# A change to a kernel

A Trainium2 kernel in raw Bass. Each change is traced through the code before it is run; then its result is given, and at the end why.

## The inputs

From the reference program:

~~~python
kernel_name = 'mk_conv_preact_d1_conv_nchw384_946706'
_drawn_inputs = setup_inputs
def setup_inputs(seed: int = 0):
    np.random.seed(seed)
    _w = jnp.asarray
    def _rec_inputs():
        import jax
        import jax.numpy as jnp
        _gk = jax.random.key(seed)
        x = -4.65e-05 + 0.9999 * jax.random.normal(jax.random.fold_in(_gk, 1), (32, 384, 64, 64), jnp.float32)
        return x
    x = _rec_inputs()
    def _L0_conv_setup():
        import jax, jax.numpy as jnp
        from jax import lax
        import numpy as np
        H, W = (64, 64)
        K = 5
        SIGMA = 0.5
        CHAN_PER_POS = 8
        INIT_STRIDE = 16
        BATCH = 32
        def _num_offsets(h, w, s):
            ny = (h - s) // s * 2 + 1
            nx = (w - s) // s * 2 + 1
            return (ny, nx, ny * nx - 1)
        def _displace(x, off_int):
            _, _, _, h, w = x.shape
            def shift_one(xp, dxy):
                dx, dy = (dxy[0], dxy[1])
                ys = jnp.arange(h) - dy
                xs = jnp.arange(w) - dx
                ym = (ys >= 0) & (ys < h)
                xm = (xs >= 0) & (xs < w)
                ysc = jnp.clip(ys, 0, h - 1)
                xsc = jnp.clip(xs, 0, w - 1)
                out = xp[:, :, ysc][:, :, :, xsc]
                return out * (ym[:, None] & xm[None, :]).astype(xp.dtype)
            return jax.vmap(shift_one, in_axes=(1, 0), out_axes=1)(x, off_int)
        key = jax.random.key(seed)
        k1, k2 = jax.random.split(key)
        ny, nx, npos = _num_offsets(H, W, INIT_STRIDE)
        C = npos * CHAN_PER_POS
        x = jax.random.normal(k1, (BATCH, C, H, W), dtype=jnp.float32)
        offs = []
        for ih in range(-(ny // 2), ny // 2 + 1):
            for iw in range(-(nx // 2), nx // 2 + 1):
                if ih == 0 and iw == 0:
                    continue
                offs.append([iw * INIT_STRIDE, ih * INIT_STRIDE])
        offset = jnp.asarray(np.array(offs, dtype=np.float32))
        offset = offset + jax.random.uniform(k2, offset.shape, dtype=jnp.float32, minval=-0.4, maxval=0.4)
        return {'x': x, 'offset': offset}
    _L0_conv_all = _L0_conv_setup()
    _L0_conv_in = {k: v for k, v in _L0_conv_all.items() if k in ('offset', )}
    del _L0_conv_all
    return {
        "x": x,
        "L0_conv_offset": _L0_conv_in["offset"],
    }
def setup_inputs(seed=0):
    import zlib
    import numpy as np
    out = dict(_drawn_inputs(seed))
    spreads = {}
    factors = {}
    for name, (base, spread) in spreads.items():
        noise = np.random.default_rng([zlib.crc32(name.encode()), seed]).standard_normal(out[name].shape)
        drawn = base * np.exp(spread * noise) if base else spread * noise
        out[name] = jnp.asarray(drawn.astype(out[name].dtype))
    for name, factor in factors.items():
        out[name] = (out[name] * factor).astype(out[name].dtype)
    return out
~~~

## The kernel

This version passes the check below.

~~~python
import concourse.bass as bass
from concourse import mybir
from contextlib import ExitStack
F32 = mybir.dt.float32
I32 = mybir.dt.int32
ALU = mybir.AluOpType
ACT = mybir.ActivationFunctionType
AX = mybir.AxisListType
BATCH, CH, HW = 32, 384, 64
P = 128
POSITIONS = 48
B = 2
LANES = 4
R = 4
BLOCKS = HW // R
SUPER = 24
NSUPER = CH // SUPER
Q = SUPER // LANES
POS = 3
QP = Q // POS
GROUPS = 2
QG = Q // GROUPS
ROW = R * HW
STEP = Q * ROW
HALF = QG * ROW
CHUNK = 2 * ROW
CHUNKS = QG
STEPS = BATCH // B
TOTAL = NSUPER * STEPS
SLOTS = 16
PAIR = 2
LEAD = 2
AHEAD = PAIR * (LEAD + 2)
RING = 4
BEHIND = 2
KINDS = R + 1
TAPS = 5
EPS = 1e-5
ROUND = 12582912.0
FAR = 200.0
OUT = 1024.0
def displaced_conv(nc: bass.Bass, x: bass.AP, offset: bass.AP, out: bass.AP):
    def tiled(a):
        return a.rearrange("(m b) (s q a) (h r) w -> m b s (a h) q (r w)", b=B, s=NSUPER, q=Q, a=LANES, r=R)
    x_t, out_t = tiled(x), tiled(out)
    off_row = offset.rearrange("(o p) k -> o (p k)", o=1)
    with ExitStack() as ctx:
        def sb(name, shape, dt=F32):
            return ctx.enter_context(nc.sbuf_tensor(name, shape, dt))
        def sem(name):
            return ctx.enter_context(nc.semaphore(name))
        xin = sb("xin", [P, SLOTS, Q, ROW])
        norm = sb("norm", [P, 2, R, Q * HW])
        y = sb("y", [P, 2, POS, R, LANES, 32])
        stats = sb("stats", [P, RING, PAIR, CHUNKS, 3 * GROUPS])
        summands = sb("summands", [P, PAIR, CHUNKS, 3 * GROUPS])
        both = sb("both", [P, 2, PAIR * GROUPS, 3])
        mean_sq = sb("mean_sq", [P, 2, PAIR * GROUPS])
        minus_mean = sb("minus_mean", [P, 2, PAIR * GROUPS])
        inner = sb("inner", [P, 2, PAIR * GROUPS])
        spread = sb("spread", [P, 2, PAIR * GROUPS])
        var = sb("var", [P, 2, PAIR * GROUPS])
        rstd = sb("rstd", [P, 2, PAIR * GROUPS])
        bias = sb("bias", [P, 2, PAIR * GROUPS])
        mhalf = sb("mhalf", [P, PAIR * GROUPS])
        ones = sb("ones", [P, P])
        next_ay = sb("next_ay", [P, POS, R, P])
        ay = sb("ay", [P, POS, R, P])
        ax = sb("ax", [P, POS, HW])
        lane_i = sb("lane_i", [P, 1], I32)
        lane = sb("lane", [P, 1])
        half_lane = sb("half_lane", [P, 1])
        low_a = sb("low_a", [P, 1])
        low = sb("low", [P, 1])
        image = sb("image", [P, 1])
        same = sb("same", [P, B])
        back = sb("back", [P, 1])
        column_i = sb("column_i", [P, P // B, B], I32)
        column = sb("column", [P, P // B, B])
        grid_i = sb("grid_i", [P, KINDS, HW], I32)
        grid = sb("grid", [P, KINDS, HW])
        src_i = sb("src_i", [P, KINDS], I32)
        src = sb("src", [P, KINDS])
        off = sb("off", [P, POSITIONS, 2])
        offc = sb("offc", [P, POSITIONS, 2])
        rnd_a = sb("rnd_a", [P, POSITIONS, 2])
        rnd = sb("rnd", [P, POSITIONS, 2])
        sub = sb("sub", [P, POSITIONS, 2])
        tap = sb("tap", [P, TAPS, POSITIONS * 2])
        tap_sq = sb("tap_sq", [P, TAPS, POSITIONS * 2])
        tap_e = sb("tap_e", [P, TAPS, POSITIONS * 2])
        tap_sum = sb("tap_sum", [P, POSITIONS, 2])
        tap_inv = sb("tap_inv", [P, POSITIONS, 2])
        shift5 = sb("shift5", [P, POSITIONS, KINDS])
        sub5 = sb("sub5", [P, POSITIONS, KINDS])
        gain = sb("gain", [P, POSITIONS])
        place5 = sb("place5", [P, POSITIONS, KINDS])
        ok_lo = sb("ok_lo", [P, POSITIONS, KINDS])
        ok_hi = sb("ok_hi", [P, POSITIONS, KINDS])
        valid5 = sb("valid5", [P, POSITIONS, KINDS])
        far5 = sb("far5", [P, POSITIONS, KINDS])
        place = sb("place", [P, POSITIONS, KINDS])
        t_int = sb("t_int", [P, POS, KINDS, HW])
        t_full = sb("t_full", [P, POS, KINDS, HW])
        t_isq = sb("t_isq", [P, POS, KINDS, HW])
        t_fsq = sb("t_fsq", [P, POS, KINDS, HW])
        t_exp = sb("t_exp", [P, POS, KINDS, HW])
        t_msk = sb("t_msk", [P, POS, KINDS, HW])
        next_ax = sb("next_ax", [P, POS, HW])
        ps = ctx.enter_context(nc.psum_tensor("ps", [P, 2, LANES, 512], F32))
        SUMS = slice(POS * P, POS * P + PAIR * GROUPS * 9)
        loaded = [sem(f"loaded{i}") for i in range(SLOTS)]
        stored = [sem(f"stored{i}") for i in range(SLOTS)]
        off_loaded = sem("off_loaded")
        bn_done = sem("bn_done")
        summands_free = sem("summands_free")
        copied = sem("copied")
        first_summands = sem("first_summands")
        summands_ready = sem("summands_ready")
        stat_summed = sem("stat_summed")
        first_sums = sem("first_sums")
        sums_ready = sem("sums_ready")
        small = sem("small")
        coef_ready = sem("coef_ready")
        norm0_ready = sem("norm0_ready")
        norm1_ready = sem("norm1_ready")
        norm1_free = sem("norm1_free")
        y_done = sem("y_done")
        y_ready = sem("y_ready")
        x_started = sem("x_started")
        x_done = sem("x_done")
        result0_ready = sem("result0_ready")
        result1_ready = sem("result1_ready")
        consts = sem("consts")
        filled = sem("filled")
        shifts = sem("shifts")
        prep = sem("prep")
        taps_sq = sem("taps_sq")
        taps_exp = sem("taps_exp")
        dist_ready = sem("dist_ready")
        sq_ready = sem("sq_ready")
        exp_ready = sem("exp_ready")
        made = sem("made")
        next_ax_ready = sem("next_ax_ready")
        next_ay_ready = sem("next_ay_ready")
        mats_ready = [sem(f"mats{k}_ready") for k in range(POS)]
        ax_ready = sem("ax_ready")
        block = ctx.enter_context(nc.Block())
        SMALLS = 6
        ADDS = 2
        PAIRS = TOTAL // PAIR
        SPARE = 1
        IOTAS = 2 * LANES + 1 + LANES + 2 * 2
        FILLS = 2
        def run(step):
            def superblock(c, head=False, tail=False):
                for s in range(STEPS):
                    step(c, s, head, tail)
            superblock(0, head=True)
            with nc_engine[0].Fori(1, NSUPER - 1) as c:
                superblock(c)
            superblock(NSUPER - 1, tail=True)
        nc_engine = [None]
        @block.sync
        def _(sync):
            sync.dma_start(off[:, :, :], off_row.to_broadcast([P, 2 * POSITIONS])).then_inc(off_loaded, 16)
            def load(c, s):
                for b in range(B):
                    sync.dma_start(xin[b:P:B, s], x_t[s, b, c]).then_inc(loaded[s], 16)
            for s in range(SLOTS):
                load(0, s)
            with sync.Fori(1, NSUPER) as c:
                for s in range(SLOTS):
                    sync.wait_ge(stored[s], 16 * B * c)
                    load(c, s)
            for s in range(SLOTS):
                sync.wait_ge(stored[s], 16 * B * NSUPER)
        @block.gpsimd
        def _(pool):
            nc_engine[0] = pool
            for a in range(LANES):
                rows = slice(32 * a, 32 * a + 32)
                pool.iota(grid_i[rows, 0:R, :], pattern=[[1, R], [-1, R], [-R, BLOCKS]], base=0,
                          channel_multiplier=R // B).then_inc(consts, 1)
                pool.iota(src_i[rows, 0:R], pattern=[[1, R]], base=0, channel_multiplier=R // B).then_inc(consts, 1)
                pool.iota(lane_i[rows], pattern=[[0, 1]], base=0, channel_multiplier=1).then_inc(consts, 1)
            pool.wait_ge(consts, 3 * LANES)
            pool.iota(column_i[:], pattern=[[0, P // B], [1, B]], base=0, channel_multiplier=0).then_inc(consts, 1)
            pool.wait_ge(consts, 3 * LANES + 1)
            for q in range(QP):
                rows = slice(64 * q, 64 * q + 64)
                pool.iota(grid_i[rows, R:KINDS, :], pattern=[[0, 1], [-1, HW]], base=0,
                          channel_multiplier=1).then_inc(consts, 1)
                pool.iota(src_i[rows, R:KINDS], pattern=[[0, 1]], base=0, channel_multiplier=1).then_inc(consts, 1)
            pool.wait_ge(consts, IOTAS)
            pool.memset(mhalf[:, :], -0.5).then_inc(filled, 1)
            def whole_distances(c):
                if c is 0:
                    pool.wait_ge(shifts, 1)
                else:
                    pool.wait_ge(made, c)
                pool.tensor_tensor(t_int[:], grid[:, None, :, :].to_broadcast([P, POS, KINDS, HW]),
                                   place[:, bass.ds(POS * c, POS), :].unsqueeze(3).to_broadcast([P, POS, KINDS, HW]),
                                   ALU.add).then_inc(dist_ready, 1)
            def full_distances(c):
                pool.wait_ge(dist_ready, 2 * c + 1)
                pool.tensor_tensor(t_full[:], t_int[:],
                                   sub5[:, bass.ds(POS * c, POS), :].unsqueeze(3).to_broadcast([P, POS, KINDS, HW]),
                                   ALU.add).then_inc(dist_ready, 1)
            def column_matrices(c):
                pool.wait_ge(made, c + 1)
                if c is not 0:
                    pool.wait_ge(ax_ready, STEPS * c)
                pool.tensor_tensor(next_ax[:], t_msk[:, :, R, :],
                                   gain[:, bass.ds(POS * c, POS)].unsqueeze(2).to_broadcast([P, POS, HW]),
                                   ALU.mult).then_inc(next_ax_ready, 1)
            def make_summands(pair, j, early=False):
                pool.wait_ge(bn_done, PAIR * CHUNKS * (pair + 1))
                if pair is not 0:
                    pool.wait_ge(stat_summed, pair)
                pool.sem_inc(summands_free, 1)
                source = stats[:, j].rearrange("p t n (g f) -> p (t n g) f", f=3)
                target = summands[:].rearrange("p t n (g f) -> p (t n g) f", f=3)
                pool.tensor_scalar(target[:, :, 1:3], source[:, :, 1:3], 1.0, 0.0, ALU.mult, ALU.add).then_inc(copied, 1)
                pool.wait_ge(copied, pair + 1)
                ready = pool.tensor_tensor(target[:, :, 0:1], source[:, :, 1:2], source[:, :, 1:2], ALU.mult)
                if early:
                    ready.then_inc(first_summands, 1)
                else:
                    ready.then_inc(summands_ready, PAIR)
            def coefficients(pair, v, early=False, used=True):
                mean = both[:, v, :, 1]
                if early:
                    pool.wait_ge(first_sums, pair + 1)
                else:
                    pool.wait_ge(sums_ready, PAIR * (pair - 1))
                if used:
                    pool.wait_ge(norm0_ready, PAIR * (pair - 1))
                    pool.wait_ge(norm1_ready, PAIR * (pair - 1))
                pool.tensor_tensor(mean_sq[:, v], mean, mean, ALU.mult).then_inc(small, 1)
                pool.tensor_scalar(minus_mean[:, v], mean, -1.0, 0.0, ALU.mult, ALU.add).then_inc(small, 1)
                pool.tensor_scalar(inner[:, v], both[:, v, :, 2], 2.0 / CHUNK, EPS, ALU.mult,
                                   ALU.add).then_inc(small, 1)
                pool.wait_ge(small, SMALLS * pair + 3)
                pool.tensor_tensor(spread[:, v], inner[:, v], both[:, v, :, 0], ALU.add).then_inc(small, 1)
                pool.wait_ge(small, SMALLS * pair + 4)
                pool.tensor_tensor(var[:, v], spread[:, v], mean_sq[:, v], ALU.subtract).then_inc(small, 1)
                pool.wait_ge(small, SMALLS * pair + 5)
                pool.tensor_tensor(rstd[:, v], var[:, v], mhalf[:, :], ALU.pow).then_inc(small, 1)
                pool.wait_ge(small, SMALLS * pair + 6)
                pool.tensor_tensor(bias[:, v], minus_mean[:, v], rstd[:, v], ALU.mult).then_inc(coef_ready, 1)
            def normalise(t, s, pair, first=False):
                pool.wait_ge(coef_ready, pair + 1)
                if not first:
                    pool.wait_ge(y_done, t - 1)
                pool.sem_inc(norm1_free, 1)
                cv, col = s // PAIR % 2, GROUPS * (s % PAIR) + 1
                cols = slice(QG * HW, 2 * QG * HW)
                pool.tensor_scalar(norm[:, s % 2, :, cols].rearrange("p r (q w) -> p q r w", w=HW),
                                   xin[:, s, QG:].rearrange("p q (r w) -> p q r w", w=HW),
                                   rstd[:, cv, col:col + 1], bias[:, cv, col:col + 1],
                                   ALU.mult, ALU.add).then_inc(norm1_ready, 1)
            whole_distances(0)
            full_distances(0)
            make_summands(0, 0, early=True)
            coefficients(0, 0, early=True, used=False)
            for s in range(PAIR):
                normalise(s, s, 0, first=True)
            column_matrices(0)
            make_summands(1, 1, early=True)
            coefficients(1, 1, early=True, used=False)
            def step(c, s, head, tail):
                t, p = STEPS * c + s, STEPS // PAIR * c + s // PAIR
                if not (tail and s + PAIR >= STEPS):
                    normalise(t + PAIR, (s + PAIR) % STEPS, STEPS // PAIR * c + (s + PAIR) // PAIR)
                if not (tail and s // PAIR + LEAD >= STEPS // PAIR):
                    if s % PAIR == 0:
                        make_summands(p + LEAD, (s // PAIR + LEAD) % RING)
                    else:
                        coefficients(p + LEAD, (s // PAIR + LEAD) % 2)
                if not tail:
                    if s == 3:
                        whole_distances(c + 1)
                    if s == 5:
                        full_distances(c + 1)
                    if s == 12:
                        column_matrices(c + 1)
            run(step)
        @block.vector
        def _(dve):
            nc_engine[0] = dve
            n = [0]
            def own(ins):
                n[0] += 1
                ins.then_inc(prep, 1)
            def settle():
                dve.wait_ge(prep, n[0])
            def tsc(o, i, s1, s2, op0, op1):
                own(nc.vector.tensor_scalar(o, i, s1, s2, op0, op1))
            def shift_and_fraction():
                dve.wait_ge(consts, IOTAS)
                own(nc.vector.tensor_copy(lane[:], lane_i[:]))
                own(nc.vector.tensor_copy(column[:], column_i[:]))
                own(nc.vector.tensor_copy(grid[:], grid_i[:]))
                own(nc.vector.tensor_copy(src[:], src_i[:]))
                settle()
                tsc(half_lane[:], lane[:], 0.5, -0.25, ALU.mult, ALU.add)
                settle()
                tsc(low_a[:], half_lane[:], ROUND, 0.0, ALU.add, ALU.add)
                settle()
                tsc(low[:], low_a[:], -ROUND, 0.0, ALU.add, ALU.add)
                settle()
                own(nc.vector.scalar_tensor_tensor(out=image[:], in0=low[:], scalar=-2.0, in1=lane[:],
                                                   op0=ALU.mult, op1=ALU.add))
                settle()
                own(nc.vector.tensor_copy(same[:, 1:2], image[:]))
                tsc(same[:, 0:1], image[:], -1.0, 1.0, ALU.mult, ALU.add)
                tsc(back[:], image[:], -float(R // B), 0.0, ALU.mult, ALU.add)
                settle()
                nc.vector.tensor_scalar(ones[:].rearrange("p (n b) -> p n b", b=B), column[:], image[:, 0:1],
                                        1.0 / (CHUNKS * P // B), ALU.is_equal, ALU.mult).then_inc(filled, 1)
                tsc(grid[:, 0:R], grid[:, 0:R], back[:, 0:1], 0.0, ALU.add, ALU.add)
                tsc(src[:, 0:R], src[:, 0:R], back[:, 0:1], 0.0, ALU.add, ALU.add)
                dve.wait_ge(off_loaded, 16)
                tsc(offc[:], off[:], FAR, -FAR, ALU.min, ALU.max)
                settle()
                tsc(rnd_a[:], offc[:], ROUND, 0.0, ALU.add, ALU.add)
                settle()
                tsc(rnd[:], rnd_a[:], -ROUND, 0.0, ALU.add, ALU.add)
                settle()
                own(nc.vector.tensor_tensor(sub[:], offc[:], rnd[:], ALU.subtract))
                for kind in range(KINDS):
                    own(nc.vector.tensor_copy(shift5[:, :, kind], rnd[:, :, 1 if kind < R else 0]))
                settle()
                for kind in range(KINDS):
                    own(nc.vector.tensor_copy(sub5[:, :, kind], sub[:, :, 1 if kind < R else 0]))
                for k in range(TAPS):
                    tsc(tap[:, k, :], sub[:].rearrange("p n k -> p (n k)"), float(k - TAPS // 2), 0.0, ALU.add, ALU.add)
                own(nc.vector.tensor_tensor(place5[:], shift5[:],
                                            src[:, None, :].to_broadcast([P, POSITIONS, KINDS]), ALU.add))
                settle()
                nc.vector.engine_nop().then_inc(taps_sq, 1)
                tsc(ok_lo[:], place5[:], 0.0, 0.0, ALU.is_ge, ALU.add)
                tsc(ok_hi[:], place5[:], float(HW - 1), 0.0, ALU.is_le, ALU.add)
                settle()
                own(nc.vector.tensor_tensor(valid5[:], ok_lo[:], ok_hi[:], ALU.mult))
                settle()
                tsc(far5[:], valid5[:], -OUT, OUT, ALU.mult, ALU.add)
                settle()
                own(nc.vector.tensor_tensor(place[:], shift5[:], far5[:], ALU.add))
                settle()
                nc.vector.engine_nop().then_inc(shifts, 1)
            def gain_sums():
                dve.wait_ge(taps_exp, 1)
                own(nc.vector.tensor_reduce(tap_sum[:].rearrange("p n k -> p (n k)"),
                                            tap_e[:].rearrange("p t m -> p m t"), AX.X, ALU.add))
            def all_gains():
                settle()
                own(nc.vector.reciprocal(tap_inv[:], tap_sum[:]))
                settle()
                own(nc.vector.tensor_tensor(gain[:], tap_inv[:, :, 0], tap_inv[:, :, 1], ALU.mult))
                settle()
            def values(c):
                dve.wait_ge(exp_ready, c + 1)
                if c is not 0:
                    dve.wait_ge(next_ax_ready, c)
                    dve.wait_ge(next_ay_ready, B * c)
                nc.vector.scalar_tensor_tensor(out=t_msk[:].rearrange("p a k w -> p (a k w)"),
                                               in0=t_isq[:].rearrange("p a k w -> p (a k w)"), scalar=4.0,
                                               in1=t_exp[:].rearrange("p a k w -> p (a k w)"),
                                               op0=ALU.is_le, op1=ALU.mult).then_inc(made, 1)
            def swap_rows(c):
                if c is not 0:
                    dve.wait_ge(y_done, STEPS * c)
                dve.wait_ge(next_ay_ready, B * (c + 1))
                for k in range(POS):
                    nc.vector.tensor_copy(ay[:, k], next_ay[:, k]).then_inc(mats_ready[k], STEPS)
            def swap_columns(c):
                dve.wait_ge(next_ax_ready, c + 1)
                if c is not 0:
                    dve.wait_ge(x_done, ADDS * STEPS * c)
                nc.vector.tensor_copy(ax[:], next_ax[:]).then_inc(ax_ready, STEPS)
            def statistics(c, s, n, pair=None):
                if n == 0:
                    dve.wait_ge(loaded[s], 16 * B * (c + 1))
                if pair is not None:
                    if isinstance(pair, int) and pair < RING + LEAD:
                        dve.wait_ge(first_summands, pair - RING + 1)
                    else:
                        dve.wait_ge(summands_ready, PAIR * (pair - RING + 1 - LEAD))
                nc.vector.bn_stats(stats[:, s // PAIR % RING, s % PAIR, n, :],
                                   xin[:, s].rearrange("p (g q) f -> p q f g", g=GROUPS)[:, n]).then_inc(bn_done, 1)
            def sums(pair, v, early=False, read=False):
                if read:
                    dve.wait_ge(coef_ready, pair - 1)
                dve.wait_ge(stat_summed, pair + 1)
                ready = nc.vector.tensor_reduce(
                    both[:, v].rearrange("p (t g) f -> p t (g f)", t=PAIR),
                    ps[:, 0, 3, SUMS].rearrange("p (t n e) -> p t e n", t=PAIR, n=CHUNKS), AX.X, ALU.add)
                if early:
                    ready.then_inc(first_sums, 1)
                else:
                    ready.then_inc(sums_ready, PAIR)
            def add_x(t, s, part):
                dve.wait_ge(x_done, ADDS * t + part + 1)
                if part == 0:
                    at = xin[:, s, 4:6, :]
                    nc.vector.tensor_tensor(at, ps[:, s % 2, 2:4, 0:ROW], at, ALU.add).then_inc(result0_ready, 1)
                else:
                    at = xin[:, s, 0:4, :].rearrange("p (k h) f -> p h k f", h=QP)
                    nc.vector.tensor_tensor(at, ps[:, s % 2, 0:2].rearrange("p h (k f) -> p h k f", k=2), at,
                                            ALU.add).then_inc(result1_ready, 1)
            def all_statistics(s):
                for part in range(CHUNKS):
                    statistics(0, s, part)
            shift_and_fraction()
            nc.vector.engine_nop().then_inc(result0_ready, SPARE)
            nc.vector.engine_nop().then_inc(result1_ready, SPARE)
            all_statistics(0)
            all_statistics(1)
            gain_sums()
            sums(0, 0, early=True)
            all_gains()
            values(0)
            all_statistics(2)
            all_statistics(3)
            swap_columns(0)
            swap_rows(0)
            sums(1, 1, early=True)
            for s in range(2 * PAIR, AHEAD):
                all_statistics(s)
            def step(c, s, head, tail):
                t, p = STEPS * c + s, STEPS // PAIR * c + s // PAIR
                if s == STEPS - PAIR and not tail:
                    swap_rows(c + 1)
                for part in range(ADDS):
                    add_x(t, s, part)
                if s % PAIR == 0:
                    if not (tail and s // PAIR + LEAD >= STEPS // PAIR):
                        sums(p + LEAD, (s // PAIR + LEAD) % 2, read=True)
                else:
                    if s == STEPS - 1 and not tail:
                        swap_columns(c + 1)
                    if not (tail and s + AHEAD >= STEPS):
                        for f in (s - 1 + AHEAD, s + AHEAD):
                            statistics(c + f // STEPS, f % STEPS, 0, p + AHEAD // PAIR if f % PAIR == 0 else None)
                            statistics(c + f // STEPS, f % STEPS, 1)
                            statistics(c + f // STEPS, f % STEPS, 2)
                    if s == 11 and not tail:
                        values(c + 1)
            run(step)
        @block.scalar
        def _(act):
            nc_engine[0] = act
            act.wait_ge(taps_sq, 1)
            nc.scalar.activation(tap_sq[:], tap[:], ACT.Square).then_inc(taps_sq, 1)
            act.wait_ge(taps_sq, 2)
            nc.scalar.activation(tap_e[:], tap_sq[:], ACT.Exp, scale=-2.0).then_inc(taps_exp, 1)
            def square(c, part):
                source, target = ((t_int, t_isq), (t_full, t_fsq))[part]
                act.wait_ge(dist_ready, 2 * c + part + 1)
                nc.scalar.activation(target[:], source[:], ACT.Square).then_inc(sq_ready, 1)
            def exponential(c):
                act.wait_ge(sq_ready, 2 * c + 2)
                nc.scalar.activation(t_exp[:], t_fsq[:], ACT.Exp, scale=-2.0).then_inc(exp_ready, 1)
            def fill_rows(c, part):
                if part == 0:
                    act.wait_ge(made, c + 1)
                    if c is not 0:
                        act.wait_ge(mats_ready[POS - 1], STEPS * c)
                nc.scalar.activation(next_ay[:].rearrange("p n r (m b) -> p n (r m) b", b=B)[:, :, :, part],
                                     t_msk[:, :, 0:R].rearrange("p n r m -> p n (r m)"), ACT.Identity,
                                     scale=same[:, part:part + 1]).then_inc(next_ay_ready, 1)
            def normalise(t, s, pair, first):
                act.wait_ge(coef_ready, pair + 1)
                if not first:
                    act.wait_ge(y_done, t - 1)
                cv, col = s // PAIR % 2, GROUPS * (s % PAIR)
                cols = slice(0, QG * HW)
                nc.scalar.activation(norm[:, s % 2, :, cols].rearrange("p r (q w) -> p q r w", w=HW),
                                     xin[:, s, 0:QG].rearrange("p q (r w) -> p q r w", w=HW),
                                     ACT.Identity, bias=bias[:, cv, col:col + 1],
                                     scale=rstd[:, cv, col:col + 1]).then_inc(norm0_ready, 1)
            def copy_y(t, v, first):
                act.wait_ge(y_done, t + 1)
                if not first:
                    act.wait_ge(x_done, ADDS * (t - 1))
                nc.scalar.activation(y[:, v].rearrange("p k r a m -> p a (k r) m"),
                                     ps[:, v, :, 0:POS * P].rearrange("p a (n m) -> p a n m", m=32),
                                     ACT.Copy).then_inc(y_ready, 1)
            square(0, 0)
            square(0, 1)
            exponential(0)
            act.wait_ge(filled, FILLS)
            for part in range(B):
                fill_rows(0, part)
            for s in range(PAIR):
                normalise(s, s, 0, True)
            def store(c, s, t):
                act.wait_ge(result0_ready, SPARE + t + 1)
                act.wait_ge(result1_ready, SPARE + t + 1)
                for b in range(B):
                    act.dma_start(out_t[s, b, c], xin[b:P:B, s]).then_inc(stored[s], 16)
            def step(c, s, head, tail):
                t = STEPS * c + s
                copy_y(t, s % 2, head and s <= 1)
                if s >= BEHIND:
                    store(c, s - BEHIND, t - BEHIND)
                elif not head:
                    store(c - 1, s - BEHIND + STEPS, t - BEHIND)
                if not (tail and s + PAIR >= STEPS):
                    normalise(t + PAIR, (s + PAIR) % STEPS, STEPS // PAIR * c + (s + PAIR) // PAIR, False)
                if not tail:
                    if s == 5:
                        square(c + 1, 0)
                    if s == 7:
                        square(c + 1, 1)
                    if s == 9:
                        exponential(c + 1)
                    if s == 13:
                        for part in range(B):
                            fill_rows(c + 1, part)
            run(step)
            for s in range(STEPS - BEHIND, STEPS):
                store(NSUPER - 1, s, TOTAL - STEPS + s)
        @block.tensor
        def _(pe):
            def sum_stats():
                nc.tensor.matmul(ps[:, 0, 3, SUMS], ones[:, :],
                                 summands[:].rearrange("p t n s -> p (t n s)"),
                                 start=True, stop=True).then_inc(stat_summed, 1)
            def y_product(k, v):
                for r in range(R):
                    for a in range(LANES):
                        rows = slice(32 * a, 32 * a + 32)
                        last = nc.tensor.matmul(ps[:, v, a, P * k:P * (k + 1)], norm[rows, v, r, P * k:P * (k + 1)],
                                                ay[rows, k, r, :], start=(r == 0), stop=(r == R - 1))
                if k == POS - 1:
                    last.then_inc(y_done, 1)
            def x_products(v):
                for k in (2, 0, 1):
                    for r in range(R):
                        for h, m in ((0, 0), (1, 0), (0, 1), (1, 1)):
                            rows, outs = slice(64 * h, 64 * h + 64), slice(64 * m, 64 * m + 64)
                            at = ROW * (k % 2) + HW * r
                            last = nc.tensor.matmul(ps[outs, v, 2 * (k // 2) + h, at:at + HW],
                                                    y[rows, v, k, r].rearrange("p a m -> p (a m)")[:, outs], ax[rows, k],
                                                    start=True, stop=True)
                    if k > 0:
                        last.then_inc(x_done, 1)
            def begin_even(number):
                pe.wait_ge(norm0_ready, number)
                pe.wait_ge(mats_ready[0], number)
                y_product(0, 0)
            def two_steps(one, more=True, last=False):
                two, three = one + 1, one + 2
                if not isinstance(one, int):
                    two, three = pe.snap(two), pe.snap(three)
                pe.wait_ge(norm1_ready, one)
                pe.wait_ge(mats_ready[1], one)
                y_product(1, 0)
                pe.wait_ge(mats_ready[2], one)
                y_product(2, 0)
                pe.wait_ge(result0_ready, one)
                pe.wait_ge(result1_ready, one)
                pe.wait_ge(norm0_ready, two)
                y_product(0, 1)
                pe.wait_ge(norm1_ready, two)
                y_product(1, 1)
                y_product(2, 1)
                pe.wait_ge(ax_ready, one)
                pe.wait_ge(y_ready, one)
                pe.sem_inc(x_started, 1)
                x_products(0)
                if more:
                    pe.wait_ge(summands_ready, one)
                    pe.wait_ge(result0_ready, two)
                    sum_stats()
                pe.wait_ge(y_ready, two)
                pe.sem_inc(x_started, 1)
                x_products(1)
                if not last:
                    pe.wait_ge(result0_ready, two)
                    pe.wait_ge(result1_ready, two)
                    if more:
                        pe.wait_ge(sums_ready, one)
                    begin_even(three)
            pe.wait_ge(filled, FILLS)
            pe.wait_ge(first_summands, 1)
            sum_stats()
            pe.wait_ge(first_sums, 1)
            pe.wait_ge(first_summands, 2)
            sum_stats()
            pe.wait_ge(first_sums, 2)
            begin_even(1)
            with pe.Fori(1, PAIR * (PAIRS - LEAD) + 1, PAIR) as one:
                two_steps(one)
            for p in range(PAIRS - LEAD, PAIRS):
                two_steps(PAIR * p + 1, more=False, last=p == PAIRS - 1)
_INS = ["x", "L0_conv_offset"]
def kernel(**inputs):
    import numpy as _np
    import concourse.bacc as _bacc
    from concourse import mybir as _mybir
    from concourse.bass_utils import run_bass_kernel_spmd as _run
    nc = _bacc.Bacc("TRN2", target_bir_lowering=False, num_devices=1)
    arrays, args = {}, []
    for name in _INS:
        a = _np.ascontiguousarray(inputs[name])
        arrays[f"in_{name}_dram"] = a
        args.append(nc.dram_tensor(f"in_{name}_dram", a.shape, _mybir.dt.from_np(a.dtype), kind="ExternalInput").ap())
    args.append(nc.dram_tensor("out_dram", (BATCH, CH, HW, HW), F32, kind="ExternalOutput").ap())
    displaced_conv(nc, *args)
    r = _run(nc, [arrays], core_ids=[0])
    return r.results[0]["out_dram"]
~~~

## The check

Each version is built for the chip and then run in the instruction-level simulator with its race detector on. The run must end, and the outputs must be finite and agree with the reference within bounds. A version can fail by a data race, a semaphore race, a deadlock, NaN or inf, wrong values, a read of memory that it has not written, or a refusal by the build. The simulator fills memory that was never written with NaN and refuses most reads of bytes that still belong to an earlier tile. The race detector takes semaphore waits and drains, with what follows from them, as order. Queue order serves between TensorE's matmuls and transposes, except in the row-tile case below; on another engine it does not order a compute instruction's write after an earlier compute instruction's read, whatever the distance. It also counts as data races, when nothing orders them, two engines on one PSUM bank and 32-partition quadrant, reads included; two matmuls from different row tiles of one tiling mode into one bank and quadrant; and two Pool instructions in which different Q7 cores both read or both write the same 16 partitions, the cores being counted from each operand's start partition. A wait on an engine's compute instruction covers its earlier compute instructions. Most reads of SBUF or PSUM bytes last written under another tensor's name are refused, padding included.

## Change 1, to the kernel above

~~~diff
--- before.py
+++ after.py
@@ -64,7 +64,6 @@
         bias = sb("bias", [P, 2, PAIR * GROUPS])
         mhalf = sb("mhalf", [P, PAIR * GROUPS])
         ones = sb("ones", [P, P])
-        next_ay = sb("next_ay", [P, POS, R, P])
         ay = sb("ay", [P, POS, R, P])
         ax = sb("ax", [P, POS, HW])
         lane_i = sb("lane_i", [P, 1], I32)
@@ -106,7 +105,6 @@
         t_fsq = sb("t_fsq", [P, POS, KINDS, HW])
         t_exp = sb("t_exp", [P, POS, KINDS, HW])
         t_msk = sb("t_msk", [P, POS, KINDS, HW])
-        next_ax = sb("next_ax", [P, POS, HW])
         ps = ctx.enter_context(nc.psum_tensor("ps", [P, 2, LANES, 512], F32))
         SUMS = slice(POS * P, POS * P + PAIR * GROUPS * 9)
         loaded = [sem(f"loaded{i}") for i in range(SLOTS)]
@@ -127,6 +125,7 @@
         norm1_free = sem("norm1_free")
         y_done = sem("y_done")
         y_ready = sem("y_ready")
+        last_lane_ready = sem("last_lane_ready")
         x_started = sem("x_started")
         x_done = sem("x_done")
         result0_ready = sem("result0_ready")
@@ -141,8 +140,6 @@
         sq_ready = sem("sq_ready")
         exp_ready = sem("exp_ready")
         made = sem("made")
-        next_ax_ready = sem("next_ax_ready")
-        next_ay_ready = sem("next_ay_ready")
         mats_ready = [sem(f"mats{k}_ready") for k in range(POS)]
         ax_ready = sem("ax_ready")
         block = ctx.enter_context(nc.Block())
@@ -210,10 +207,10 @@
             def column_matrices(c):
                 pool.wait_ge(made, c + 1)
                 if c is not 0:
-                    pool.wait_ge(ax_ready, STEPS * c)
-                pool.tensor_tensor(next_ax[:], t_msk[:, :, R, :],
+                    pool.wait_ge(x_done, ADDS * STEPS * c)
+                pool.tensor_tensor(ax[:], t_msk[:, :, R, :],
                                    gain[:, bass.ds(POS * c, POS)].unsqueeze(2).to_broadcast([P, POS, HW]),
-                                   ALU.mult).then_inc(next_ax_ready, 1)
+                                   ALU.mult).then_inc(ax_ready, STEPS)
             def make_summands(pair, j, early=False):
                 pool.wait_ge(bn_done, PAIR * CHUNKS * (pair + 1))
                 if pair is not 0:
@@ -269,23 +266,25 @@
             column_matrices(0)
             make_summands(1, 1, early=True)
             coefficients(1, 1, early=True, used=False)
+            make_summands(2, 2)
             def step(c, s, head, tail):
                 t, p = STEPS * c + s, STEPS // PAIR * c + s // PAIR
                 if not (tail and s + PAIR >= STEPS):
                     normalise(t + PAIR, (s + PAIR) % STEPS, STEPS // PAIR * c + (s + PAIR) // PAIR)
-                if not (tail and s // PAIR + LEAD >= STEPS // PAIR):
-                    if s % PAIR == 0:
-                        make_summands(p + LEAD, (s // PAIR + LEAD) % RING)
-                    else:
+                if s % PAIR == 1:
+                    if not (tail and s // PAIR + LEAD >= STEPS // PAIR):
                         coefficients(p + LEAD, (s // PAIR + LEAD) % 2)
+                    if not (tail and s // PAIR + LEAD + 1 >= STEPS // PAIR):
+                        make_summands(p + LEAD + 1, (s // PAIR + LEAD + 1) % RING)
                 if not tail:
                     if s == 3:
                         whole_distances(c + 1)
                     if s == 5:
                         full_distances(c + 1)
-                    if s == 12:
+                    if s == STEPS - 1:
                         column_matrices(c + 1)
             run(step)
+            pool.engine_nop().then_inc(summands_ready, PAIR * LEAD)
         @block.vector
         def _(dve):
             nc_engine[0] = dve
@@ -363,23 +362,12 @@
             def values(c):
                 dve.wait_ge(exp_ready, c + 1)
                 if c is not 0:
-                    dve.wait_ge(next_ax_ready, c)
-                    dve.wait_ge(next_ay_ready, B * c)
+                    dve.wait_ge(ax_ready, STEPS * c)
+                    dve.wait_ge(mats_ready[POS - 1], STEPS * c)
                 nc.vector.scalar_tensor_tensor(out=t_msk[:].rearrange("p a k w -> p (a k w)"),
                                                in0=t_isq[:].rearrange("p a k w -> p (a k w)"), scalar=4.0,
                                                in1=t_exp[:].rearrange("p a k w -> p (a k w)"),
                                                op0=ALU.is_le, op1=ALU.mult).then_inc(made, 1)
-            def swap_rows(c):
-                if c is not 0:
-                    dve.wait_ge(y_done, STEPS * c)
-                dve.wait_ge(next_ay_ready, B * (c + 1))
-                for k in range(POS):
-                    nc.vector.tensor_copy(ay[:, k], next_ay[:, k]).then_inc(mats_ready[k], STEPS)
-            def swap_columns(c):
-                dve.wait_ge(next_ax_ready, c + 1)
-                if c is not 0:
-                    dve.wait_ge(x_done, ADDS * STEPS * c)
-                nc.vector.tensor_copy(ax[:], next_ax[:]).then_inc(ax_ready, STEPS)
             def statistics(c, s, n, pair=None):
                 if n == 0:
                     dve.wait_ge(loaded[s], 16 * B * (c + 1))
@@ -390,17 +378,25 @@
                         dve.wait_ge(summands_ready, PAIR * (pair - RING + 1 - LEAD))
                 nc.vector.bn_stats(stats[:, s // PAIR % RING, s % PAIR, n, :],
                                    xin[:, s].rearrange("p (g q) f -> p q f g", g=GROUPS)[:, n]).then_inc(bn_done, 1)
-            def sums(pair, v, early=False, read=False):
+            def sums(pair, v, early=False, read=False, evicted=None):
                 if read:
                     dve.wait_ge(coef_ready, pair - 1)
                 dve.wait_ge(stat_summed, pair + 1)
+                if evicted is not None:
+                    dve.wait_ge(y_ready, evicted)
                 ready = nc.vector.tensor_reduce(
                     both[:, v].rearrange("p (t g) f -> p t (g f)", t=PAIR),
-                    ps[:, 0, 3, SUMS].rearrange("p (t n e) -> p t e n", t=PAIR, n=CHUNKS), AX.X, ALU.add)
+                    ps[:, pair if early else 0, :, SUMS].rearrange("p a (t n e) -> p t e a n", t=PAIR, n=CHUNKS),
+                    AX.XY, ALU.add)
                 if early:
                     ready.then_inc(first_sums, 1)
                 else:
                     ready.then_inc(sums_ready, PAIR)
+            def copy_last_lane(t):
+                dve.wait_ge(y_done, t + 1)
+                nc.vector.tensor_copy(y[:, 1].rearrange("p k r a m -> p a (k r) m")[:, LANES - 1],
+                                      ps[:, 1, LANES - 1, 0:POS * P].rearrange("p (n m) -> p n m", m=32)
+                                      ).then_inc(last_lane_ready, PAIR)
             def add_x(t, s, part):
                 dve.wait_ge(x_done, ADDS * t + part + 1)
                 if part == 0:
@@ -415,7 +411,6 @@
                     statistics(0, s, part)
             shift_and_fraction()
             nc.vector.engine_nop().then_inc(result0_ready, SPARE)
-            nc.vector.engine_nop().then_inc(result1_ready, SPARE)
             all_statistics(0)
             all_statistics(1)
             gain_sums()
@@ -424,28 +419,31 @@
             values(0)
             all_statistics(2)
             all_statistics(3)
-            swap_columns(0)
-            swap_rows(0)
             sums(1, 1, early=True)
-            for s in range(2 * PAIR, AHEAD):
-                all_statistics(s)
+            nc.vector.engine_nop().then_inc(result1_ready, SPARE)
+            def pair_statistics(c, s, p, reduced):
+                for f in (s, s + 1):
+                    for part in range(CHUNKS):
+                        if reduced and f > s and part == CHUNKS - 1:
+                            reduced()
+                        statistics(c + f // STEPS, f % STEPS, part, p if f == s and part == 0 else None)
+            pair_statistics(0, 4, None, None)
+            pair_statistics(0, 6, None, lambda: sums(LEAD, LEAD % 2, read=True, evicted=1))
             def step(c, s, head, tail):
                 t, p = STEPS * c + s, STEPS // PAIR * c + s // PAIR
-                if s == STEPS - PAIR and not tail:
-                    swap_rows(c + 1)
+                if s % PAIR == 0:
+                    copy_last_lane(t + 1)
                 for part in range(ADDS):
                     add_x(t, s, part)
-                if s % PAIR == 0:
-                    if not (tail and s // PAIR + LEAD >= STEPS // PAIR):
-                        sums(p + LEAD, (s // PAIR + LEAD) % 2, read=True)
-                else:
-                    if s == STEPS - 1 and not tail:
-                        swap_columns(c + 1)
+                if s % PAIR == 1:
+                    reduced = None
+                    if not (tail and s // PAIR + LEAD + 1 >= STEPS // PAIR):
+                        def reduced():
+                            sums(p + LEAD + 1, (s // PAIR + LEAD + 1) % 2, read=True, evicted=t + PAIR)
                     if not (tail and s + AHEAD >= STEPS):
-                        for f in (s - 1 + AHEAD, s + AHEAD):
-                            statistics(c + f // STEPS, f % STEPS, 0, p + AHEAD // PAIR if f % PAIR == 0 else None)
-                            statistics(c + f // STEPS, f % STEPS, 1)
-                            statistics(c + f // STEPS, f % STEPS, 2)
+                        pair_statistics(c, s - 1 + AHEAD, p + AHEAD // PAIR, reduced)
+                    elif reduced:
+                        reduced()
                     if s == 11 and not tail:
                         values(c + 1)
             run(step)
@@ -463,14 +461,14 @@
             def exponential(c):
                 act.wait_ge(sq_ready, 2 * c + 2)
                 nc.scalar.activation(t_exp[:], t_fsq[:], ACT.Exp, scale=-2.0).then_inc(exp_ready, 1)
-            def fill_rows(c, part):
-                if part == 0:
+            def fill_rows(c, k):
+                if k == 0:
                     act.wait_ge(made, c + 1)
-                    if c is not 0:
-                        act.wait_ge(mats_ready[POS - 1], STEPS * c)
-                nc.scalar.activation(next_ay[:].rearrange("p n r (m b) -> p n (r m) b", b=B)[:, :, :, part],
-                                     t_msk[:, :, 0:R].rearrange("p n r m -> p n (r m)"), ACT.Identity,
-                                     scale=same[:, part:part + 1]).then_inc(next_ay_ready, 1)
+                for part in range(B):
+                    filled_k = nc.scalar.activation(ay[:, k].rearrange("p r (m b) -> p (r m) b", b=B)[:, :, part],
+                                                    t_msk[:, k, 0:R].rearrange("p r m -> p (r m)"), ACT.Identity,
+                                                    scale=same[:, part:part + 1])
+                filled_k.then_inc(mats_ready[k], STEPS)
             def normalise(t, s, pair, first):
                 act.wait_ge(coef_ready, pair + 1)
                 if not first:
@@ -482,20 +480,22 @@
                                      ACT.Identity, bias=bias[:, cv, col:col + 1],
                                      scale=rstd[:, cv, col:col + 1]).then_inc(norm0_ready, 1)
             def copy_y(t, v, first):
+                lanes = LANES - v
                 act.wait_ge(y_done, t + 1)
                 if not first:
                     act.wait_ge(x_done, ADDS * (t - 1))
-                nc.scalar.activation(y[:, v].rearrange("p k r a m -> p a (k r) m"),
-                                     ps[:, v, :, 0:POS * P].rearrange("p a (n m) -> p a n m", m=32),
+                nc.scalar.activation(y[:, v].rearrange("p k r a m -> p a (k r) m")[:, 0:lanes],
+                                     ps[:, v, 0:lanes, 0:POS * P].rearrange("p a (n m) -> p a n m", m=32),
                                      ACT.Copy).then_inc(y_ready, 1)
             square(0, 0)
             square(0, 1)
             exponential(0)
             act.wait_ge(filled, FILLS)
-            for part in range(B):
-                fill_rows(0, part)
-            for s in range(PAIR):
-                normalise(s, s, 0, True)
+            fill_rows(0, 0)
+            normalise(0, 0, 0, True)
+            fill_rows(0, 1)
+            fill_rows(0, 2)
+            normalise(1, 1, 0, True)
             def store(c, s, t):
                 act.wait_ge(result0_ready, SPARE + t + 1)
                 act.wait_ge(result1_ready, SPARE + t + 1)
@@ -508,6 +508,9 @@
                     store(c, s - BEHIND, t - BEHIND)
                 elif not head:
                     store(c - 1, s - BEHIND + STEPS, t - BEHIND)
+                if s == STEPS - 1 and not tail:
+                    for k in range(POS):
+                        fill_rows(c + 1, k)
                 if not (tail and s + PAIR >= STEPS):
                     normalise(t + PAIR, (s + PAIR) % STEPS, STEPS // PAIR * c + (s + PAIR) // PAIR, False)
                 if not tail:
@@ -517,18 +520,21 @@
                         square(c + 1, 1)
                     if s == 9:
                         exponential(c + 1)
-                    if s == 13:
-                        for part in range(B):
-                            fill_rows(c + 1, part)
             run(step)
+            act.wait_ge(norm0_ready, TOTAL)
+            act.sem_inc(norm0_ready, 1)
+            act.wait_ge(mats_ready[0], TOTAL)
+            act.sem_inc(mats_ready[0], 1)
             for s in range(STEPS - BEHIND, STEPS):
                 store(NSUPER - 1, s, TOTAL - STEPS + s)
         @block.tensor
         def _(pe):
-            def sum_stats():
-                nc.tensor.matmul(ps[:, 0, 3, SUMS], ones[:, :],
-                                 summands[:].rearrange("p t n s -> p (t n s)"),
-                                 start=True, stop=True).then_inc(stat_summed, 1)
+            def sum_stats(v):
+                for a in range(LANES):
+                    rows = slice(32 * a, 32 * a + 32)
+                    last = nc.tensor.matmul(ps[:, v, a, SUMS], ones[rows, :],
+                                            summands[rows].rearrange("p t n s -> p (t n s)"), start=True, stop=True)
+                last.then_inc(stat_summed, 1)
             def y_product(k, v):
                 for r in range(R):
                     for a in range(LANES):
@@ -552,13 +558,13 @@
                 pe.wait_ge(norm0_ready, number)
                 pe.wait_ge(mats_ready[0], number)
                 y_product(0, 0)
-            def two_steps(one, more=True, last=False):
-                two, three = one + 1, one + 2
-                if not isinstance(one, int):
-                    two, three = pe.snap(two), pe.snap(three)
+            def two_steps(one):
+                two, three = pe.snap(one + 1), pe.snap(one + 2)
                 pe.wait_ge(norm1_ready, one)
                 pe.wait_ge(mats_ready[1], one)
                 y_product(1, 0)
+                pe.wait_ge(summands_ready, one)
+                sum_stats(0)
                 pe.wait_ge(mats_ready[2], one)
                 y_product(2, 0)
                 pe.wait_ge(result0_ready, one)
@@ -569,34 +575,26 @@
                 y_product(1, 1)
                 y_product(2, 1)
                 pe.wait_ge(ax_ready, one)
+                pe.wait_ge(sums_ready, one)
                 pe.wait_ge(y_ready, one)
                 pe.sem_inc(x_started, 1)
                 x_products(0)
-                if more:
-                    pe.wait_ge(summands_ready, one)
-                    pe.wait_ge(result0_ready, two)
-                    sum_stats()
+                pe.wait_ge(last_lane_ready, one)
                 pe.wait_ge(y_ready, two)
                 pe.sem_inc(x_started, 1)
                 x_products(1)
-                if not last:
-                    pe.wait_ge(result0_ready, two)
-                    pe.wait_ge(result1_ready, two)
-                    if more:
-                        pe.wait_ge(sums_ready, one)
-                    begin_even(three)
+                pe.wait_ge(result0_ready, two)
+                pe.wait_ge(result1_ready, two)
+                begin_even(three)
             pe.wait_ge(filled, FILLS)
             pe.wait_ge(first_summands, 1)
-            sum_stats()
+            sum_stats(0)
             pe.wait_ge(first_sums, 1)
+            begin_even(1)
             pe.wait_ge(first_summands, 2)
-            sum_stats()
-            pe.wait_ge(first_sums, 2)
-            begin_even(1)
-            with pe.Fori(1, PAIR * (PAIRS - LEAD) + 1, PAIR) as one:
+            sum_stats(1)
+            with pe.Fori(1, TOTAL + 1, PAIR) as one:
                 two_steps(one)
-            for p in range(PAIRS - LEAD, PAIRS):
-                two_steps(PAIR * p + 1, more=False, last=p == PAIRS - 1)
 _INS = ["x", "L0_conv_offset"]
 def kernel(**inputs):
     import numpy as _np
~~~

### Trace

**Step 1. The hunks in order.**
- Buffers: `next_ay` and `next_ax` go. Semaphores: `last_lane_ready` arrives; `next_ax_ready` and `next_ay_ready` go.
- Pool `column_matrices`: writes `ax` directly, waits `x_done`, increments `ax_ready` by 16, and moves to s == 15.
- Pool: an extra `make_summands(2, 2)`; in steps, summands for p+3 at odd s; a final nop adds 4 to `summands_ready`.
- DVE `values`: waits on `ax_ready` and `mats_ready[2]`; both swaps removed.
- DVE `sums`: reads four banks, reduces XY, optional wait on `y_ready`. `copy_last_lane` is new. The `result1_ready` spare moves after `sums(1, 1)`. Statistics and sums are interleaved.
- ACT: `fill_rows` writes `ay` per k; `copy_y` skips lane 3 for v = 1; `fill_rows` moves to s == 15; at the end +1 on `norm0_ready` and `mats_ready[0]`.
- PE: `sum_stats(v)` is four K=32 matmuls; `two_steps` loses `more` and `last`; one Fori covers all 128 pairs.

**Step 2. Constants.** NSUPER = 384/24 = 16, STEPS = 32/2 = 16, TOTAL = 256, PAIRS = 128. Q = 6, CHUNKS = 3, SUMS = columns 384 to 420 of a 512-column bank.

**Step 3. Does `ax` change under a reader?** `column_matrices(c+1)` waits `x_done >= 32*(c+1)`, which is every x product of superblocks 0..c. PE resumes on `ax_ready >= one`, and 16(c+1)+1 needs the next increment. `t_msk` is rewritten by `values` only after `ax_ready >= 16*c` and `mats_ready[2] >= 16*c`, so both readers of the older mask are covered.

**Step 4. Does `ay` change under a reader?** At s == 15, ACT has already passed `act.wait_ge(y_done, t + 1)` in `copy_y`, so all y products of superblock c have finished. PE's `begin_even(three)` with three = 16(c+1)+1 waits on `mats_ready[0]`, which reaches that only after `fill_rows(c+1, 0)`. k = 1 and 2 have their own waits. Each increment sits on the second part's activation, and a wait on it covers the first part. Closed.

**Step 5. Legality of `sum_stats`.** Row tile a reads partitions 32a..32a+31 of `ones` and `summands` and writes bank 4v+a, so each row tile has its own bank. `y_product` puts the same row tile in the same bank. It sits between y groups k=1 and k=2, each finished with its own r = 0..3, so the cleared has_written bits (the Trainium skill, PSUM page: whole bank, quadrants written) break no open group. The four partial sums add up to the old full contraction.

**Step 6. Does the DVE reduction collide with PE or ACT on banks 0..3?** The first call is `sums(2, 0, read=True, evicted=1)`: `y_ready >= 1` means ACT has copied step 0, hence `y_product(2, 0)` had finished too. At t = 1 the call is `sums(3, 1, evicted=3)`: step 2's copy is done. PE's next write into banks 0..3 is `x_products(0)`, after `pe.wait_ge(sums_ready, one)`. That wait is also necessary since k = 1 fills columns 256 to 512 of banks 0 and 1, over SUMS. The read pattern has four free dims (t, e, a, n) with a and n innermost, matching XY; the output is [P, 2, 6]. No conflict here.

**Step 7. The early sums.** `sum_stats(0)`, then `first_sums >= 1`, then `begin_even(1)` writes banks 0..3: ordered. `sum_stats(1)` fills banks 4..7, and `sums(1, 1, early=True)` reads `ps[:, 1]`. The first `y_product(0, 1)` waits `result1_ready >= 1`, and that spare nop now follows the reduction on DVE. Ordered.

**Step 8. `copy_last_lane`.** It writes lane 3 of `y[:, 1]` from bank 7 while ACT copies banks 4..6: different banks, different bytes. The earlier reader, `x_products(1)` of step t-1, is covered because DVE passed both `x_done` waits of t-1. The count is 2 per even step: one = 1 needs 2, one = 3 needs 4, one = 255 needs 256 after 128 copies. It balances.

**Step 9. Start-up order.** DVE blocks inside the second `pair_statistics` on `stat_summed >= 3`. That needs `make_summands(2, 2)`, with `bn_done >= 18` supplied by stats of steps 0..5, which DVE has already issued. PE reaches `sum_stats(0)` after `norm1_ready >= 1` and `mats_ready[1] >= 1`, both available. The early phase moves on.

A middle trip, one = 17 (p = 8): it needs `summands_ready >= 17`, so pair 10 (value 18). Pool makes it at s = 15 of c = 0 with p = 7, before `column_matrices(1)`. DVE gives sums 10 at the same step. Progress continues.

**Step 10. The last trips: do all waits in the widened Fori have suppliers?** Formerly the last two pairs ran with `more=False`, which skipped both `summands_ready` and `sums_ready`. Now every trip executes `pe.wait_ge(summands_ready, one)` and `pe.wait_ge(sums_ready, one)`, for one = 1, 3, ..., 255.
- `summands_ready`: pairs 2..127 give 126 × 2 = 252, and the Pool nop adds `PAIR * LEAD` = 4, so 256. Enough for 255.
- `norm0_ready`: 256 plus ACT's 1 = 257; `begin_even(257)` is met. `mats_ready[0]`: 256 + 1 = 257, met.
- `result0_ready` and `result1_ready`: 1 + 256 = 257 against 256, met.
- `ax_ready`: 16 × 16 = 256, met.
- `sums_ready`: only `ready.then_inc(sums_ready, PAIR)` in the non-early `sums`.

**Step 11. Count `sums_ready` by hand.** Early sums 0 and 1 go to `first_sums`. One call in the prologue handles pair 2. The loop calls `sums(p + 3)` at odd s unless `tail and s // 2 + 3 >= 8`. Superblocks 0..14 give p = 0..119, so 120 calls for pairs 3..122. The tail gives s // 2 = 0..4, so 5 calls for pairs 123..127. Total 126 calls, 252.

Trip one = 251 needs 251: met by 252. Trip one = 253 needs 253, and the final value is 252. No printed nop or `sem_inc` raises `sums_ready` further; the compensating lines cover only `summands_ready`, `norm0_ready` and `mats_ready[0]`.

**Step 12. Consequence.** PE stops before `x_products(0)` of step 252. DVE then waits at step 252 in `add_x` for `x_done >= 505`, which stays at 504. ACT stalls on the same chain through its `x_done` waits and the result waits of `store`, and SP waits for the last `stored` values. Nobody left can issue a `sums`: the tail's remaining odd steps have `reduced = None`. The stop holds on every schedule.

**Step 13. Weighing.** The reused buffers, the four-bank reduction and the split copy all close on named waits. The hang is certain: `pe.wait_ge(sums_ready, one)` at one = 253 outlasts a supply of 252. No data race or semaphore race was found that would come earlier. The forecast is a deadlock in the last two pairs.

Verdict before the run: it deadlocks (chance of passing: 3 in 100).

### Result

The version deadlocked.

~~~text
DeadlockException: Deadlock detected!
simulate(): machine quiescent with 40 timeline(s) still parked — deadlock:
  Core 0: PL waits for PE, PE waits for PL.
  The program has branches, so an instruction said to be still to come may never run.
  Core 0: PL is stuck at I-1177 (EventSemaphore, just before kernel.py:256): y_done (Sem146) is 252 and must be >= 253. PE I-2835 (Matmult, kernel.py:542) ad
~~~

## Trying a fix

PL is parked in `normalise(254)` of step 252: `y_done` is 252 and must be 253. The message is cut after PE I-2835, likely the matmul that adds to `y_done`. The change put `pe.wait_ge(summands_ready, one)` before `y_product(2, 0)`. At one = 253 the pairs 2..127 supply only 252; the missing 4 come from Pool's nop after `run(step)`, behind that same `normalise`. Step 10 counted this supply without its place. Steps 11 and 12 found the second shortage: `sums_ready` also ends at 252. The repair must supply both counts after pair 127 and before step 252. Tail step s = 11 suits both engines: summands 127 and sums 127 come at s = 9. Own-semaphore waits of 252 precede the nops.

~~~diff
--- before.py
+++ after.py
@@ -284,6 +284,8 @@
                     if s == STEPS - 1:
                         column_matrices(c + 1)
+                if tail and s == 11:
+                    pool.wait_ge(summands_ready, PAIR * (PAIRS - LEAD))
+                    pool.engine_nop().then_inc(summands_ready, PAIR * LEAD)
             run(step)
-            pool.engine_nop().then_inc(summands_ready, PAIR * LEAD)
         @block.vector
         def _(dve):
@@ -447,4 +449,7 @@
                     if s == 11 and not tail:
                         values(c + 1)
+                    if s == 11 and tail:
+                        dve.wait_ge(sums_ready, PAIR * (PAIRS - LEAD))
+                        nc.vector.engine_nop().then_inc(sums_ready, PAIR * LEAD)
             run(step)
         @block.scalar
~~~

Both semaphores reach 256 before Pool and DVE enter step 252, so trips 253 and 255 pass. Each extra 4 follows the increments that earlier waits counted, so no semaphore race is expected. The last two `sum_stats(0)` reread finished summands and write sums that nobody reads. `begin_even(257)` has its counts of 257. The remaining risk is a data fault in steps never reached before, or a report that the deadlock masked. Chance of passing: 87 in 100.

The patched version passed the check.

The run confirms that the patched version ends and agrees with the reference; it was not run on a chip. Both top-ups went in together, so neither is proven alone. The patch cures the fault and gives up no part of the change. "must supply both counts [...] before step 252" is too strong: only the count for 253 is due first, and DVE could also pay inside step 252, between `copy_last_lane(253)` and `add_x`.

## Why change 1 failed

The deciding rule comes from the code: each engine's stream blocks at its own wait, so an increment behind that wait cannot help to release it. A program-end total may suffice while its place does not. The second shortage is a plain one: no increment of `sums_ready` was left at all, and PE would have met that wait later in the same trip. No run showed this stop by itself. In the passing kernel `more=False` skipped both waits in the last two pairs. A chip would hang too.

The trace in hindsight. The predicted outcome came, but by an earlier stop than the trace named. Step 11's count of `sums_ready` is right, and the patched version supplies what it lacked.

Step 10, false: "so 256. Enough for 255"; the nop's 4 could not arrive before trip 253 needed them.

Step 12, false: "PE stops before `x_products(0)`"; it stops earlier in that trip, before `sum_stats(0)`. Also false there: "DVE then waits at step 252 in `add_x`"; `copy_last_lane(253)` comes first and needs `y_done >= 254`. ACT does not stall through its `x_done` waits and the result waits of `store`: `copy_y` at step 252 waits first for `y_done >= 253`.

To carry over. When a loop is widened over peeled trips and top-up increments replace skipped waits, count each semaphore at the trip that waits, not at program end, and check that the topping-up engine can reach its increment without that trip.
